# A change to a kernel

A Trainium2 kernel in Tile for eight cores. Each change is traced through the code before it is run; then its result is given, and at the end why.

## The inputs

From the reference program:

~~~python
kernel_name = 'mk_decoder_postln_d1_seqx_r8_ee6d6b'
~~~

The reference program's inputs, by name, type and shape, before any split over the cores:

~~~text
x: bfloat16 [2, 512, 128]
ctx_1024: bfloat16 [2, 154, 128]
L0_attn_Wq: bfloat16 [128, 128]
L0_attn_Wk: bfloat16 [128, 128]
L0_attn_Wv: bfloat16 [128, 128]
L0_attn_Wf: bfloat16 [128, 16]
L0_attn_Wbet: bfloat16 [128, 16]
L0_attn_Wo: bfloat16 [128, 128]
L0_attn_delta: bfloat16 [16]
L0_attn_lamb_params: bfloat16 [128]
L0_attn_norm_weight: bfloat16 [128]
L0_attn_gate_w1: bfloat16 [128, 8]
L0_attn_gate_w2: bfloat16 [8, 128]
L0_xattn_Wq: bfloat16 [128, 128]
L0_xattn_bq: bfloat16 [128]
L0_xattn_Wk: bfloat16 [128, 128]
L0_xattn_bk: bfloat16 [128]
L0_xattn_Wv: bfloat16 [128, 128]
L0_xattn_bv: bfloat16 [128]
L0_xattn_Wo: bfloat16 [128, 128]
L0_xattn_bo: bfloat16 [128]
L0_ffn_keys: bfloat16 [16, 128]
L0_ffn_w1: bfloat16 [16, 512, 128]
L0_ffn_b1: bfloat16 [16, 512]
L0_ffn_w2: bfloat16 [16, 128, 512]
L0_ffn_b2: bfloat16 [16, 128]
L0_ffn_rw: bfloat16 [16, 128]
L0_ffn_rb: bfloat16 [16]
~~~

## The kernel

This version passes the check below.

~~~python
import contextlib
import ml_dtypes
import numpy as np
import concourse.bass as bass
import concourse.tile as tile
from concourse import mybir
BF = mybir.dt.bfloat16
F32 = mybir.dt.float32
AF = mybir.ActivationFunctionType
OP = mybir.AluOpType
AX = mybir.AxisListType.X
P = 128
H = 16
DH = 8
NEG = -30000.0
NK = 154
DUM = (2, 2, 2, 3, 2)
LEAD = 4
WARM = (3, 1, 1, 9, 2, 1, 3, 0, 1, 4)
SPLIT = (0, 3, 6, 9, 12, 15, 16)
NCH = 20
EXP = 16
def input_shard_spec():
    return {
        "x": ("core_a", None, None),
        "ctx_1024": ("core_a", None, None),
    }
def _tables():
    idx = np.arange(P)
    ident = (idx[:, None] == idx[None, :]).astype(np.float32)
    le = (idx[:, None] <= idx[None, :]).astype(np.float32)
    gt = (idx[:, None] > idx[None, :]).astype(np.float32)
    neg = np.where(idx[None, :] < idx[:, None], NEG, 0.0)
    block = (idx[:, None] // DH == (np.arange(256)[None, :] // 16)).astype(np.float32)
    ones = np.ones((P, P), np.float32)
    tail = np.zeros((P, 4), np.float32)
    own = np.zeros((P, NCH, 2), np.float32)
    for c in range(NCH):
        for a in range(2):
            own[:, c, a] = (P * c + idx) // NK == (P * c) // NK + a
    hm = (idx[:, None] // DH == np.arange(H)[None, :]).astype(np.float32)
    had = np.array([[1.0]])
    while had.shape[0] < P:
        had = np.block([[had, had], [had, -had]])
    msel = np.repeat((idx[:, None] % DH == np.arange(DH)[None, :]).astype(np.float32), 16, axis=1)
    bf = np.concatenate([ident, le, gt, neg, block, ones, -ident, msel, ones / P, tail, hm, had, own.reshape(P, 2 * NCH)], axis=1).astype(ml_dtypes.bfloat16)
    rowsel = (idx[:, None] % DH == np.arange(DH)[None, :]).astype(np.float32)
    hmask = (idx[:, None] // DH == np.arange(H)[None, :]).astype(np.float32)
    fp = np.concatenate([rowsel, hmask, ident], axis=1).astype(np.float32)
    per = np.zeros((8, P, 7), np.float32)
    for core in range(8):
        for j in range(3):
            live = j < core % 4
            per[core, :, j] = 1.0 if live else 0.0
            per[core, :, 4 + j] = 0.0 if live else NEG
    return bf, fp, per
def kernel(tc, ins, outs):
    nc = tc.nc
    V, S, G, T, SP = nc.vector, nc.scalar, nc.gpsimd, nc.tensor, nc.sync
    bf_np, fp_np, per_np = _tables()
    bfd = nc.inline_tensor(bf_np, name="tab_bf")
    fpd = nc.inline_tensor(fp_np, name="tab_fp")
    perd = nc.inline_tensor(per_np, name="tab_per")
    out = outs[0]
    with contextlib.ExitStack() as es:
        sb = es.enter_context(tc.sbuf_pool(name="sb", bufs=1))
        wk_ = es.enter_context(tc.sbuf_pool(name="wk", bufs=3))
        pp = es.enter_context(tc.psum_pool(name="pp", bufs=6))
        es.enter_context(nc.allow_low_precision(reason="bf16 products are summed in fp32 or are bf16 by design"))
        es.enter_context(nc.allow_non_contiguous_dma(reason="small strided parameter loads"))
        def bank(dtype=F32):
            return pp.tile([P, 512 if dtype == F32 else 1024], dtype, name="bank", tag="bank")
        with tc.manual_schedule(engines={V.engine, S.engine, T.engine, G.engine}):
            res = _layer(nc, tc, es, ins, (bfd, fpd, perd), sb, wk_, bank)
            every = sb.tile([P, 8 * P], BF, name="every")
            with tc.collective(replica_groups=[list(range(8))], shared_outs=[every[:]], sems=1) as cc:
                (recv,) = cc.sems
                cc.remote_dma_broadcast_einops(every[:], res[:], remote_sem=recv, repeat="R (a b) f -> S (R a) (b f)", sizes={"b": 8})
                cc.wait_inc(recv, 16, acquire=[every[:]])
        SP.dma_start(out=out[:, :, :].rearrange("b s d -> (b s d)").rearrange("(p f) -> p f", p=P), in_=every[:])
def _layer(nc, tc, es, ins, tabs, sb, wk_, bank):
        V, S, G, T, SP = nc.vector, nc.scalar, nc.gpsimd, nc.tensor, nc.sync
        bfd, fpd, perd = tabs
        xall = sb.tile([P, 4, P], BF, name="xall")
        xo = sb.tile([P, P], BF, name="xo")
        wall = sb.tile([P, 424], BF, name="wall")
        tb = sb.tile([P, 1300], BF, name="tb")
        idt = sb.tile([P, P], BF, name="idt")
        tf = sb.tile([P, 152], F32, name="tf")
        per = sb.tile([P, 7], F32, name="per")
        ident = idt[:]
        le = tb[:, 128:256]
        gt = tb[:, 256:384]
        negm = tb[:, 384:512]
        block = tb[:, 512:768]
        ones = tb[:, 768:896]
        nident = tb[:, 896:1024]
        avg = tb[:, 1152:1280]
        msel = tb[:, 1024:1152]
        hmb = tb[:, 1284:1300]
        rowsel = tf[:, 0:8]
        hmask = tf[:, 8:24]
        identf = tf[:, 24:152]
        xb = ins["x"][0]
        hadm = sb.tile([P, P + 2 * NCH], BF, name="hadm")
        had = hadm[:, 0:P]
        own = hadm[:, P:]
        wz = sb.tile([P, 512], BF, name="wz")
        V.memset(wz[:], 0.0)
        S.preload_act_table_set("natural_log_exp_and_others")
        pec = T.partition_id() % 4
        delta = sb.tile([P, H], BF, name="delta")
        lamp = sb.tile([P, P], BF, name="lamp")
        gw2 = sb.tile([8, P], BF, name="gw2")
        SP.dma_start(out=xall[:], in_=xb.rearrange("(c p) d -> p c d", p=P))
        S.dma_start(out=idt[:], in_=bfd[:, 0:128])
        SP.dma_start(out=wall[:, 384:400], in_=ins["L0_attn_Wf"][:, :])
        SP.dma_start(out=wall[:, 400:416], in_=ins["L0_attn_Wbet"][:, :])
        S.dma_start(out=tb[:, 1152:1300], in_=bfd[:, 1152:1300])
        G.dma_start(out=lamp[:], in_=ins["L0_attn_lamb_params"][:].rearrange("(o n) -> o n", o=1).broadcast_to([P, P]))
        G.dma_start(out=delta[:], in_=ins["L0_attn_delta"][:].rearrange("(o n) -> o n", o=1).broadcast_to([P, H]))
        S.dma_start(out=wall[:, 128:256], in_=ins["L0_attn_Wk"][:, :])
        SP.dma_start(out=wall[:, 256:384], in_=ins["L0_attn_Wv"][:, :])
        G.dma_start(out=wall[:, 0:128], in_=ins["L0_attn_Wq"][:, :])
        SP.dma_start(out=tb[:, 0:1152], in_=bfd[:, 0:1152])
        pid = SP.partition_id()
        SP.dma_start(out=per[:], in_=perd[bass.ds(pid, 1), :, :].rearrange("o p c -> (o p) c"))
        w1T = [sb.tile([P, 4, 512], BF, name=f"w1T{e}") for e in range(4)]
        w2T = [sb.tile([P, 4, 512], BF, name=f"w2T{e}") for e in range(4)]
        def load_w1(e4):
            SP.dma_start_transpose(out=w1T[e4][:].rearrange("p e f -> p (e f)"), in_=ins["L0_ffn_w1"][4 * e4 : 4 * e4 + 4].rearrange("e f d -> (e f) d"))
        def load_w2(e4):
            SP.dma_start_transpose(out=w2T[e4][:], in_=ins["L0_ffn_w2"][4 * e4 : 4 * e4 + 4].rearrange("e d f -> (e d) f"))
        SP.dma_start(out=tf[:], in_=fpd[:, :])
        SP.dma_start(out=wall[:, 416:424], in_=ins["L0_attn_gate_w1"][:, :])
        SP.dma_start(out=gw2[:], in_=ins["L0_attn_gate_w2"][:, :])
        cx0 = sb.tile([P, P], BF, name="cx0")
        cx1 = sb.tile([26, P], BF, name="cx1")
        SP.dma_start(out=cx0[:], in_=ins["ctx_1024"][0][0:128, :])
        SP.dma_start(out=cx1[:], in_=ins["ctx_1024"][0][128:154, :])
        xw = sb.tile([P, 4, P], BF, name="xw")
        for n_, nm in ((1, "Wk"), (2, "Wv")):
            SP.dma_start(out=xw[:, n_], in_=ins["L0_xattn_" + nm][:, :])
        xbc = sb.tile([P, 3], BF, name="xbc")
        for n_, nm in ((1, "bk"), (2, "bv")):
            G.dma_start(out=xbc[:, n_ : n_ + 1], in_=ins["L0_xattn_" + nm][:].rearrange("(p o) -> p o", o=1))
        SP.dma_start(out=xo[:], in_=xb[bass.ds((pid % 4) * P, P), :])
        for n_, nm in ((0, "Wq"), (3, "Wo")):
            SP.dma_start(out=xw[:, n_], in_=ins["L0_xattn_" + nm][:, :])
        Wo = sb.tile([P, P], BF, name="Wo")
        SP.dma_start(out=Wo[:], in_=ins["L0_attn_Wo"][:, :])
        nw = sb.tile([P, 1], BF, name="nw")
        SP.dma_start(out=nw[:], in_=ins["L0_attn_norm_weight"][:].rearrange("(p o) -> p o", o=1))
        bo = sb.tile([P, P], BF, name="bo")
        SP.dma_start(out=bo[:], in_=ins["L0_xattn_bo"][:].rearrange("(o n) -> o n", o=1).broadcast_to([P, P]))
        keys = sb.tile([16, P], BF, name="keys")
        rw = sb.tile([16, P], BF, name="rw")
        rb = sb.tile([16, 1], BF, name="rb")
        SP.dma_start(out=keys[:], in_=ins["L0_ffn_keys"][:, :])
        SP.dma_start(out=rw[:], in_=ins["L0_ffn_rw"][:, :])
        SP.dma_start(out=rb[:], in_=ins["L0_ffn_rb"][:].rearrange("(p o) -> p o", o=1))
        b2 = sb.tile([P, P], BF, name="b2")
        V.memset(b2[:], 0.0)
        SP.dma_start(out=b2[0:16], in_=ins["L0_ffn_b2"][:, :])
        SP.dma_start(out=hadm[:], in_=bfd[:, 1300 : 1428 + 2 * NCH])
        bo_c = sb.tile([P, 1], BF, name="bo_c")
        SP.dma_start(out=bo_c[:], in_=ins["L0_xattn_bo"][:].rearrange("(p o) -> p o", o=1))
        for e4 in range(4):
            load_w1(e4)
        for e4 in range(4):
            load_w2(e4)
        eps6 = sb.tile([P, 1], F32, name="eps6")
        eps5 = sb.tile([P, 1], F32, name="eps5")
        V.memset(eps6[:], 1e-6)
        V.memset(eps5[:], 1e-5)
        mhalf = sb.tile([P, 1], F32, name="mhalf")
        V.memset(mhalf[:], -0.5)
        onesf = sb.tile([16, P], F32, name="onesf")
        V.memset(onesf[:], 1.0)
        vt9 = sb.tile([P, NCH, 2, 9], BF, name="vt9")
        V.memset(vt9[:], 1.0)
        p1 = sb.tile([P, NCH * P], BF, name="p1")
        V.memset(p1[:, H * NK :], 0.0)
        def warm(n, cols=512, after=None):
            wp = bank()
            lhs = wz[:, 0:128] if after is None else after
            for _ in range(n):
                T.matmul(wp[0 : lhs.shape[1], 0:cols], lhsT=lhs, rhs=wz[:, 0:cols], start=True, stop=True)
        warm(4)
        xT = sb.tile([P, 4, P], BF, name="xT")
        tp0 = bank(BF)
        T.transpose(tp0[:, 0:128], xall[:].rearrange("p c d -> p (c d)")[:, bass.ds(pec * P, P)], ident)
        for j in range(3):
            T.transpose(tp0[:, 128 * (j + 1) : 128 * (j + 2)], xall[:, j], ident)
        V.tensor_copy(xT[:], tp0[:, 0:512].rearrange("p (c t) -> p c t", c=4))
        kvpool = tc.psum_pool(name="kvp", bufs=1)
        kvc = kvpool.__enter__()
        kb_ = kvc.tile([P, 4, P], F32, name="kb_")
        vb_ = kvc.tile([P, 4, P], F32, name="vb_")
        zb = bank()
        z4 = zb[:, 0:128].rearrange("p (c n) -> p c n", c=4)
        for c in range(4):
            T.matmul(z4[:, c], lhsT=xT[:, c], rhs=wall[:, 384:416], start=(c == 0), stop=False, skip_group_check=True)
        T.matmul(z4[:, :, 0:16], lhsT=avg, rhs=delta[:].rearrange("p (o h) -> p o h", o=1).broadcast_to([P, 4, 16]), start=False, stop=True, skip_group_check=True)
        kTb = bank()
        ssb = bank()
        qb = ssb[:, 256:384]
        T.matmul(kTb[:], lhsT=wall[:, 128:256], rhs=xT[:].rearrange("p c t -> p (c t)"), start=True, stop=True)
        for c in range(4):
            T.matmul(kb_[:, c], lhsT=xT[:, c], rhs=wall[:, 128:256], start=(c == 0), stop=(c == 3), skip_group_check=True)
        for c in range(4):
            T.matmul(vb_[:, c], lhsT=xT[:, c], rhs=wall[:, 256:384], start=(c == 0), stop=(c == 3), skip_group_check=True)
        T.matmul(qb, lhsT=xT[:, 0], rhs=wall[:, 0:128], start=True, stop=True, skip_group_check=True)
        T.matmul(ssb[:, 128:256], lhsT=wall[:, 0:128], rhs=xT[:, 0], start=True, stop=True, skip_group_check=True)
        sqT = sb.tile([P, 5, P], BF, name="sqT")
        def norms(c0, c1):
            for c in range(c0, c1):
                T.matmul(ssb[:, 16 * c : 16 * c + 16], lhsT=sqT[:, c], rhs=hmb, start=True, stop=True, skip_group_check=True)
        lam = sb.tile([P, P], F32, name="lam")
        lam2 = sb.tile([P, P], F32, name="lam2")
        S.activation(lam[:], lamp[:], AF.Abs)
        S.activation(lam[:], lam[:], AF.Exp, scale=-1.0)
        G.tensor_scalar(out=lam2[:], in0=lamp[:], scalar1=0.0, scalar2=0.25, op0=OP.max, op1=OP.add)
        S.activation(lam[:], lam[:], AF.Ln, bias=1.0)
        G.tensor_tensor(out=lam[:], in0=lam[:], in1=lam2[:], op=OP.add)
        az = sb.tile([P, 4, 32], F32, name="az")
        lnk = sb.tile([P, 5, 16], F32, name="lnk")
        kraw = sb.tile([P, 4, P], BF, name="kraw")
        kT3 = kTb[:].rearrange("p (c t) -> p c t", c=4)
        S.activation(az[:], z4, AF.Abs)
        S.activation(az[:], az[:], AF.Exp, scale=-1.0)
        S.activation(sqT[:, 0:2], kT3[:, 0:2], AF.Square)
        S.activation(az[:], az[:], AF.Ln, bias=1.0)
        S.activation(sqT[:, 2:4], kT3[:, 2:4], AF.Square)
        norms(0, 4)
        S.activation(lnk[:, 0:4], ssb[:, 0:64].rearrange("p (c h) -> p c h", c=4), AF.Ln, bias=eps6[:, 0:1])
        S.activation(kraw[:], kb_[:], AF.Copy)
        ls = sb.tile([P, 4, 32], F32, name="ls")
        V.scalar_tensor_tensor(out=ls[:], in0=z4, scalar=0.0, in1=az[:], op0=OP.min, op1=OP.subtract)
        mlf = sb.tile([P, 3, 16], BF, name="mlf")
        V.tensor_tensor(out=mlf[:], in0=ls[:, 1:4, 0:16], in1=per[:, 0:3].rearrange("p (c o) -> p c o", o=1).broadcast_to([P, 3, 16]), op=OP.mult)
        lbm = sb.tile([P, 4, 16], F32, name="lbm")
        G.tensor_tensor(out=lbm[:], in0=ls[:, :, 16:32], in1=per[:, 3:7].rearrange("p (c o) -> p c o", o=1).broadcast_to([P, 4, 16]), op=OP.add)
        L = sb.tile([P, H, P], BF, name="L")
        def lop(eng, h):
            if eng is S:
                S.activation(L[:, h], le, AF.Copy, scale=ls[:, 0, h : h + 1])
            elif eng is V:
                V.tensor_scalar(out=L[:, h], in0=le, scalar1=ls[:, 0, h : h + 1], scalar2=None, op0=OP.mult)
            else:
                G.tensor_scalar(out=L[:, h], in0=le, scalar1=ls[:, 0, h : h + 1], scalar2=1.0, op0=OP.mult, op1=OP.mult)
        X = sb.tile([P, 4, 16, 2], F32, name="X")
        rps = bank()
        for h in (2, 5, 4, 8):
            lop(G, h)
        S.activation(sqT[:, 4], ssb[:, 128:256], AF.Square)
        for h in (0, 13, 14):
            lop(S, h)
        for j in range(3):
            o = rps[:, 16 * j : 16 * j + 16]
            T.matmul(o, lhsT=gt, rhs=mlf[:, j], start=(j == 0), stop=(j == 2), skip_group_check=True)
            for jj in range(j + 1, 3):
                T.matmul(o, lhsT=ones, rhs=mlf[:, jj], start=False, stop=(jj == 2), skip_group_check=True)
        dsb = []
        for b in range(4):
            ds_ = bank()
            T.matmul(ds_[:], lhsT=ident, rhs=negm.rearrange("p (o t) -> p o t", o=1).broadcast_to([P, 4, P]), start=True, stop=False)
            dsb.append(ds_)
        norms(4, 5)
        lop(V, 1)
        lop(V, 3)
        V.scalar_tensor_tensor(out=X[:, :, :, 1], in0=lnk[:, 0:4], scalar=-0.5, in1=lbm[:], op0=OP.mult, op1=OP.add)
        lop(V, 6)
        V.tensor_tensor(out=X[:, 1:4, :, 1], in0=X[:, 1:4, :, 1], in1=rps[:, 0:48].rearrange("p (c h) -> p c h", c=3), op=OP.add)
        lop(V, 7)
        V.scalar_tensor_tensor(out=X[:, :, :, 0], in0=lnk[:, 0:4], scalar=-0.5, in1=X[:, :, :, 1], op0=OP.mult, op1=OP.add)
        S.activation(X[:, 1:4], X[:, 1:4], AF.Exp)
        S.activation(X[:, 0], X[:, 0], AF.Exp)
        for h in (9, 10, 11, 12):
            lop(V, h)
        kvs = sb.tile([P, 4, H, 2, 8], BF, name="kvs")
        G.tensor_tensor(
            out=kvs[:, 1:4, :, 0].rearrange("p c h i -> p (c h) i"), in0=kraw[:, 1:4].rearrange("p c (h i) -> p (c h) i", i=8),
            in1=X[:, 1:4, :, 0:1].rearrange("p c h o -> p (c h) o").broadcast_to([P, 48, 8]), op=OP.mult)
        lfrep = sb.tile([P, H, 8], BF, name="lfrep")
        G.tensor_copy(lfrep[:], ls[:, 0, 0:16].rearrange("p (h o) -> p h o", o=1).broadcast_to([P, H, 8]))
        rq = sb.tile([P, 16], F32, name="rq")
        D = sb.tile([P, H, P], BF, name="D")
        for b in range(4):
            if b == 3:
                V.tensor_tensor(
                    out=kvs[:, 1:4, :, 1].rearrange("p c h i -> p (c h) i"), in0=vb_[:, 1:4].rearrange("p c (h i) -> p (c h) i", i=8),
                    in1=X[:, 1:4, :, 1:2].rearrange("p c h o -> p (c h) o").broadcast_to([P, 48, 8]), op=OP.mult)
                V.tensor_tensor(out=kvs[:, 0, :, 0], in0=kraw[:, 0].rearrange("p (h i) -> p h i", i=8), in1=X[:, 0, :, 0:1].broadcast_to([P, H, 8]), op=OP.mult)
                V.tensor_tensor(out=kvs[:, 0, :, 1], in0=vb_[:, 0].rearrange("p (h i) -> p h i", i=8), in1=X[:, 0, :, 1:2].broadcast_to([P, H, 8]), op=OP.mult)
                sps = bank()
                for j in range(3):
                    T.matmul(sps[:, 0:256], lhsT=kraw[:, j + 1], rhs=kvs[:, j + 1].rearrange("p h a i -> p (h a i)"), start=(j == 0), stop=(j == 2))
            T.matmul(dsb[b][:], lhsT=gt, rhs=L[:, 4 * b : 4 * b + 4], start=False, stop=True)
            for _ in range(DUM[b]):
                T.matmul(rps[:, 256:512], lhsT=wz[:, 0:128], rhs=wz[:, 0:256], start=True, stop=True, skip_group_check=True)
            S.activation(D[:, 4 * b : 4 * b + 4], dsb[b][:].rearrange("p (h t) -> p h t", h=4), AF.Exp)
            if b == 0:
                lop(S, 15)
        eps_ = bank()
        T.matmul(eps_[:, 0:128], lhsT=lfrep[:].rearrange("p h i -> p (h i)"), rhs=le, start=True, stop=True)
        E = sb.tile([P, P], BF, name="E")
        S.activation(E[:], eps_[:, 0:128], AF.Exp)
        S.activation(lnk[:, 4], ssb[:, 64:80], AF.Ln, bias=eps6[:, 0:1])
        S.activation(rq[:], lnk[:, 4], AF.Exp, scale=-0.5)
        hps = [bank() for _ in range(4)]
        for _ in range(DUM[4]):
            T.matmul(hps[0][:], lhsT=wz[:, 0:128], rhs=wz[:], start=True, stop=True, skip_group_check=True)
        U = sb.tile([P, H, 8, 16], BF, name="U")
        def uop(eng, h0, h1):
            n = h1 - h0
            eng.tensor_tensor(
                out=U[:, h0:h1], in0=kraw[:, 0, 8 * h0 : 8 * h1].rearrange("p (h i o) -> p h i o", i=8, o=1).broadcast_to([P, n, 8, 16]),
                in1=kvs[:, 0, h0:h1].rearrange("p h a j -> p h (a j)").rearrange("p h (o j) -> p h o j", o=1).broadcast_to([P, n, 8, 16]), op=OP.mult)
        M = sb.tile([P, H, 8, 16], BF, name="M")
        smask = sb.tile([P, 256], BF, name="smask")
        def mop(hb):
            V.tensor_tensor(
                out=M[:, hb : hb + 4], in0=smask[:].rearrange("p (h o j) -> p h o j", o=1, j=16)[:, hb : hb + 4].broadcast_to([P, 4, 8, 16]),
                in1=msel.rearrange("p (o i j) -> p o i j", o=1, i=8).broadcast_to([P, 4, 8, 16]), op=OP.mult)
        Mm = sb.tile([P, H, 9, 8], F32, name="Mm")
        W = sb.tile([P, H, 8, 9, 8], F32, name="W")
        uop(G, 6, 8)
        uop(G, 8, 12)
        uop(G, 12, 16)
        uop(V, 0, 4)
        V.tensor_tensor(out=smask[:], in0=sps[:, 0:256], in1=block, op=OP.mult)
        mop(0)
        uop(V, 4, 6)
        mop(4)
        mop(8)
        mop(12)
        S.activation(Mm[:, :, 8, 0], qb.rearrange("p (h i) -> p h i", i=8)[:, :, 0], AF.Copy)
        S.activation(W[:, :, 1:8, 8, 0], qb.rearrange("p (h i) -> p h i", i=8)[:, :, 1:8], AF.Copy)
        Hb = sb.tile([P, H, 8, 8], F32, name="Hb")
        Hg = sb.tile([P, H, 8, 8], BF, name="Hg")
        def du(b):
            for hh in range(4):
                h = 4 * b + hh
                T.matmul(hps[b][:, 128 * hh : 128 * hh + 128], lhsT=D[:, h], rhs=U[:, h].rearrange("p i j -> p (i j)"), start=(hh == 0), stop=False, skip_group_check=True)
        def em(b):
            T.matmul(hps[b][:], lhsT=E[:], rhs=M[:, 4 * b : 4 * b + 4].rearrange("p h i j -> p (h i j)"), start=False, stop=True, skip_group_check=True)
            h4 = hps[b][:].rearrange("p (h i j) -> p h i j", h=4, i=8)
            S.activation(Mm[:, 4 * b : 4 * b + 4, 0:8, 0], h4[:, :, :, 0], AF.Copy)
            S.activation(W[:, 4 * b : 4 * b + 4, 1:8, 0:8, 0].rearrange("p h j r -> p h r j"), h4[:, :, :, 1:8], AF.Copy)
        lam3 = lam[:].rearrange("p (h i) -> p h i", i=8)
        def ridge(h0, h1):
            wd = W[:, h0:h1].rearrange("p h j r s -> p h (j r s)")[:, :, 80:576:80]
            G.tensor_tensor(out=wd, in0=wd, in1=lam3[:, h0:h1, 1:8], op=OP.add)
        du(0)
        em(0)
        du(1)
        em(1)
        ridge(0, 8)
        du(2)
        em(2)
        du(3)
        em(3)
        ridge(8, 16)
        for b in range(4):
            h4 = hps[b][:].rearrange("p (h i j) -> p h i j", h=4, i=8)
            S.activation(Hb[:, 4 * b : 4 * b + 4].rearrange("p h j i -> p h i j"), h4[:, :, :, 8:16], AF.Copy, scale=-1.0)
        kvpool.__exit__(None, None, None)
        pt = es.enter_context(tc.psum_pool(name="pt", bufs=2))
        gps = bank()
        T.matmul(gps[0:8, 0:128], lhsT=wall[:, 416:424], rhs=xT[:, 0], start=True, stop=True)
        g1 = sb.tile([8, P], BF, name="g1")
        S.activation(g1[:], gps[0:8, 0:128], AF.Copy)
        cps = bank(BF)
        T.transpose(cps[:, 0:128], cx0[:], ident)
        T.transpose(cps[:, 128:154], cx1[:], ident[0:26, 0:26])
        cxT = sb.tile([P, 2, NK], BF, name="cxT")
        S.activation(cxT[:], cps[:, 0:NK].rearrange("p (o k) -> p o k", o=1).broadcast_to([P, 2, NK]), AF.Copy)
        gps2 = bank()
        T.matmul(gps2[:, 0:128], lhsT=g1[:], rhs=gw2[:], start=True, stop=True)
        gz = sb.tile([P, P], F32, name="gz")
        ga = sb.tile([P, P], F32, name="ga")
        S.activation(gz[:], gps2[:, 0:128], AF.Relu, scale=-1.0)
        S.activation(ga[:], gps2[:, 0:128], AF.Abs)
        sc = 1.0 / np.sqrt(8.0)
        bks = sb.tile([P, 1], F32, name="bks")
        G.tensor_scalar(out=bks[:], in0=xbc[:, 1:2], scalar1=float(sc), scalar2=1.0, op0=OP.mult, op1=OP.mult)
        kps = bank()
        T.matmul(kps[:, 0:NK], lhsT=xw[:, 1], rhs=cxT[:, 0], start=True, stop=True)
        kT = sb.tile([P, NK], F32, name="kT")
        S.activation(kT[:], kps[:, 0:NK], AF.Identity, bias=bks[:, 0:1], scale=float(sc))
        S.activation(ga[:], ga[:], AF.Exp, scale=-1.0)
        kbk = sb.tile([P, H, NK], BF, name="kbk")
        vt = sb.tile([P, NCH, 2, 9], BF, name="vt")
        bvb = sb.tile([P, P], BF, name="bvb")
        bob = sb.tile([P, P], BF, name="bob")
        nwf = sb.tile([P, 1], F32, name="nwf")
        Wo2 = sb.tile([P, P], BF, name="Wo2")
        WoT = sb.tile([P, 2, P], BF, name="WoT")
        Woh = sb.tile([P, 2, P], BF, name="Woh")
        Wqh = sb.tile([P, P], BF, name="Wqh")
        w1h = sb.tile([P, EXP, 512], BF, name="w1h")
        k2 = sb.tile([16, P], F32, name="k2")
        ks = sb.tile([16, 1], F32, name="ks")
        hid = sb.tile([16, 16], BF, name="hid")
        cst = sb.tile([16, 1], F32, name="cst")
        cd = sb.tile([16, 16], F32, name="cd")
        constb = sb.tile([P, 16], F32, name="constb")
        wrT = sb.tile([P, 16], F32, name="wrT")
        wrN = sb.tile([P, 2, 16], BF, name="wrN")
        wrF = sb.tile([P, 16], F32, name="wrF")
        wrH = sb.tile([P, 2, 16], BF, name="wrH")
        x1h = sb.tile([P, P], BF, name="x1h")
        x2h = sb.tile([P, P], BF, name="x2h")
        def kb_mask(eng, h):
            if eng is S:
                S.activation(kbk[:, h], kT[:], AF.Copy, scale=hmask[:, h : h + 1])
            else:
                G.tensor_scalar(out=kbk[:, h], in0=kT[:], scalar1=hmask[:, h : h + 1], scalar2=1.0, op0=OP.mult, op1=OP.mult)
        def heads_of(c):
            return (P * c) // NK, (min(P * (c + 1), H * NK) - 1) // NK + 1
        def values():
            vps = bank()
            cxr = cxT[:].rearrange("p a k -> p (a k)")
            for c in range(NCH):
                h0 = heads_of(c)[0]
                n = min(16, P - 8 * h0)
                T.matmul(vps[:, 16 * c : 16 * c + n], lhsT=cxr[:, (P * c) % NK : (P * c) % NK + P], rhs=xw[:, 2, 8 * h0 : 8 * h0 + n], start=(c == 0), stop=(c == NCH - 1), skip_group_check=True)
            T.matmul(vps[:, 16 * NCH - 8 : 16 * NCH], lhsT=wz[:, 0:128], rhs=wz[:, 0:8], start=False, stop=True, skip_group_check=True)
            S.activation(vt9[:, :, :, 0:8], vps[:, 0 : 16 * NCH].rearrange("p (c a i) -> p c a i", a=2, i=8), AF.Copy)
            S.activation(ga[:], ga[:], AF.Ln, bias=1.0)
        def gate_sum():
            G.tensor_tensor(out=gz[:], in0=gz[:], in1=ga[:], op=OP.add)
        def gate_exp():
            S.activation(gz[:], gz[:], AF.Exp, scale=-1.0)
        def gate_q():
            g3 = gz[:].rearrange("p (h i) -> p h i", i=8)
            G.tensor_tensor(out=g3, in0=g3, in1=rq[:].rearrange("p (h o) -> p h o", o=1).broadcast_to([P, H, 8]), op=OP.mult)
        def gate_fold(h0, h1):
            G.tensor_tensor(out=Hg[:, h0:h1], in0=Hb[:, h0:h1], in1=gz[:].rearrange("p (h i o) -> p h i o", i=8, o=1)[:, h0:h1].broadcast_to([P, h1 - h0, 8, 8]), op=OP.mult)
        def out_weights():
            S.activation(nwf[:], nw[:], AF.Copy)
            S.activation(k2[:], keys[:], AF.Square, accum_out=ks[:])
            S.activation(Wo2[:], Wo[:], AF.Copy, scale=nwf[:, 0:1])
            S.activation(hid[:], ident[0:16, 0:16], AF.Copy, scale=0.5)
            wot = bank(BF)
            T.transpose(wot[:, 0:128], xw[:, 3], ident)
            T.transpose(wot[:, 128:256], Wo2[:], ident)
            S.activation(WoT[:], wot[:, 0:256].rearrange("p (a n) -> p a n", a=2), AF.Copy)
        def out_weights_h():
            woh = bank()
            T.matmul(woh[:, 0:128], lhsT=WoT[:, 0], rhs=had, start=True, stop=False, skip_group_check=True)
            T.matmul(woh[:, 128:256], lhsT=WoT[:, 1], rhs=had, start=False, stop=False, skip_group_check=True)
            T.matmul(woh[:, 256:384], lhsT=had, rhs=xw[:, 0], start=False, stop=True, skip_group_check=True)
            S.activation(Woh[:], woh[:, 0:256].rearrange("p (a n) -> p a n", a=2), AF.Copy)
            S.activation(Wqh[:], woh[:, 256:384], AF.Copy, scale=1.0 / P)
        def up_weights(e):
            t_ = bank()
            T.matmul(t_[:], lhsT=had, rhs=w1T[e // 4][:, e % 4], start=True, stop=True)
            S.activation(w1h[:, e], t_[:], AF.Copy, scale=1.0 / P)
        def spread():
            G.tensor_tensor(out=vt[:], in0=vt9[:], in1=own.rearrange("p (c a u) -> p c a u", a=2, u=1).broadcast_to([P, NCH, 2, 9]), op=OP.mult)
            G.tensor_copy(bvb[:], xbc[:, 2:3].broadcast_to([P, P]))
            G.tensor_copy(bob[:], bo_c[:].broadcast_to([P, P]))
        def router_a():
            G.memset(x1h[:, 0:1], 1.0)
            G.memset(x2h[:, 0:1], 1.0)
            G.tensor_tensor(out=cst[:], in0=rb[:], in1=ks[:], op=OP.subtract)
            G.tensor_scalar(out=cd[:], in0=identf[0:16, 0:16], scalar1=cst[:, 0:1], scalar2=0.5, op0=OP.mult, op1=OP.mult)
        def router_b(wps):
            T.matmul(wps[:, 0:16], lhsT=keys[:], rhs=ident[0:16, 0:16], start=True, stop=False, skip_group_check=True)
            T.matmul(wps[:, 0:16], lhsT=rw[:], rhs=hid[:], start=False, stop=True, skip_group_check=True)
            T.matmul(wps[:, 16:32], lhsT=onesf[:], rhs=cd[:], start=True, stop=True, skip_group_check=True)
        def router_e(wps):
            S.activation(wrT[:], wps[:, 0:16], AF.Copy)
            S.activation(wrN[:, 0], wrT[:], AF.Copy)
            S.activation(constb[:], wps[:, 16:32], AF.Copy)
            G.tensor_tensor(out=wrN[:, 1], in0=wrT[:], in1=wrN[:, 0], op=OP.subtract)
        def router_c(wps):
            for k in range(2):
                T.matmul(wps[:, 32:48], lhsT=had, rhs=wrN[:, k], start=(k == 0), stop=(k == 1), skip_group_check=True)
        def router_f(wps):
            S.activation(wrF[:], wps[:, 32:48], AF.Copy, scale=1.0 / P)
            S.activation(wrF[0:1], wps[0:1, 32:48], AF.Copy, scale=0.0)
            S.activation(wrH[:, 0], wrF[:], AF.Copy)
            G.tensor_tensor(out=wrH[:, 1], in0=wrF[:], in1=wrH[:, 0], op=OP.subtract)
        masks = [(lambda h=h: kb_mask(G, h)) for h in range(H)]
        work = [values, out_weights, out_weights_h]
        for e in range(EXP):
            work.append(lambda e=e: up_weights(e))
        work.insert(8, gate_sum)
        work.insert(11, gate_exp)
        work += [gate_q, lambda: gate_fold(0, 8), lambda: gate_fold(8, 16), router_a]
        for h in range(4, 7):
            work += [masks[h], (lambda h=h: kb_mask(S, h + 4))]
        work += [masks[h] for h in (7, 11, 12, 13, 14, 15, 0, 1, 2, 3)]
        work.append(spread)
        Lp = sb.tile([P, H, 9, 8], F32, name="Lp")
        rd = sb.tile([P, H], F32, name="rd")
        tmp = sb.tile([P, H, 8], F32, name="tmp")
        xs = sb.tile([P, H, 8], BF, name="xs")
        pr = sb.tile([P, H, 8, 8], BF, name="pr")
        og = sb.tile([P, H, 8], F32, name="og")
        o2 = sb.tile([P, H, 8], F32, name="o2")
        om = sb.tile([P, H], F32, name="om")
        ob = sb.tile([P, H, 8], BF, name="ob")
        halves = ((0, 8), (8, 16))
        def solver(h0, h1):
            n_ = h1 - h0
            hs = slice(h0, h1)
            yield V.tensor_tensor(out=Mm[:, hs, 0, 0], in0=Mm[:, hs, 0, 0], in1=lam3[:, hs, 0], op=OP.add)
            for j in range(8):
                n = 9 - j
                if j:
                    yield V.tensor_tensor(
                        out=W[:, hs, j, j:9, j], in0=Lp[:, hs, j:9, j - 1], in1=Mm[:, hs, j, j - 1 : j].broadcast_to([P, n_, n]), op=OP.mult)
                    yield V.tensor_reduce(out=Mm[:, hs, j:9, j], in_=W[:, hs, j, j:9, 0 : j + 1], axis=AX, op=OP.add)
                yield V.reciprocal(rd[:, hs], Mm[:, hs, j, j])
                last = V.scalar_tensor_tensor(
                    out=Lp[:, hs, j + 1 : 9, j], in0=Mm[:, hs, j + 1 : 9, j], scalar=-1.0,
                    in1=rd[:, hs].rearrange("p (h o) -> p h o", o=1).broadcast_to([P, n_, 8 - j]), op0=OP.mult, op1=OP.mult)
                if j < 6:
                    q_ = j + 2
                    G.tensor_tensor(
                        out=W[:, hs, q_, q_:9, 1:q_], in0=Lp[:, hs, q_:9, 0 : q_ - 1],
                        in1=Mm[:, hs, q_, 0 : q_ - 1].rearrange("p h (o k) -> p h o k", o=1).broadcast_to([P, n_, 9 - q_, q_ - 1]), op=OP.mult)
                yield last
            for r in range(7, 0, -1):
                yield V.tensor_tensor(out=tmp[:, hs, 0:r], in0=Lp[:, hs, r, 0:r], in1=Lp[:, hs, 8, r : r + 1].broadcast_to([P, n_, r]), op=OP.mult)
                yield V.tensor_tensor(out=Lp[:, hs, 8, 0:r], in0=Lp[:, hs, 8, 0:r], in1=tmp[:, hs, 0:r], op=OP.add)
            yield V.tensor_copy(xs[:, hs], Lp[:, hs, 8, :])
            yield V.tensor_tensor(out=pr[:, hs], in0=Hg[:, hs], in1=xs[:, hs].rearrange("p h (o i) -> p h o i", o=1).broadcast_to([P, n_, 8, 8]), op=OP.mult)
            yield V.tensor_tensor(out=pr[:, hs, :, 0:4], in0=pr[:, hs, :, 0:4], in1=pr[:, hs, :, 4:8], op=OP.add)
            yield V.tensor_tensor(out=pr[:, hs, :, 0:2], in0=pr[:, hs, :, 0:2], in1=pr[:, hs, :, 2:4], op=OP.add)
            yield V.tensor_tensor(out=og[:, hs], in0=pr[:, hs, :, 0], in1=pr[:, hs, :, 1], op=OP.add)
            yield V.tensor_tensor(out=o2[:, hs], in0=og[:, hs], in1=og[:, hs], op=OP.mult)
            yield V.tensor_reduce(out=om[:, hs], in_=o2[:, hs], axis=AX, op=OP.add)
            S.activation(om[:, hs], om[:, hs], AF.Ln, bias=eps5[:, 0:1], scale=1.0 / 8)
            S.activation(om[:, hs], om[:, hs], AF.Exp, scale=-0.5)
            for _ in range(LEAD if h0 == 0 else 0):
                yield True
            yield V.tensor_tensor(out=ob[:, hs], in0=og[:, hs], in1=om[:, hs].rearrange("p (h o) -> p h o", o=1).broadcast_to([P, n_, 8]), op=OP.mult)
        streams = [solver(*hv) for hv in halves]
        for _ in range(LEAD):
            next(streams[0])
        ticks = 0
        while streams:
            streams = [g for g in streams if next(g, None) is not None]
            ticks += 1
            if ticks > 3 and work:
                work.pop(0)()
        assert not work
        SP.dma_start(out=w1h[0:1], in_=ins["L0_ffn_b1"][:, :].rearrange("(o e) f -> o e f", o=1))
        SP.dma_start(out=Wqh[0:1], in_=ins["L0_xattn_bq"][:].rearrange("(o n) -> o n", o=1))
        def rstd_of(ps, name):
            r_ = sb.tile([P, 1], F32, name=name)
            jk = sb.tile([P, P], BF, name="jk", tag="jk", bufs=2)
            S.activation(jk[:, 1:128], ps[:, 1:128], AF.Square, accum_out=r_[:])
            S.activation(r_[:], r_[:], AF.Ln, bias=eps5[:, 0:1], scale=1.0 / (P * P))
            S.activation(r_[:], r_[:], AF.Exp, scale=-0.5)
            return r_
        def transposed(src, name):
            t_ = bank(BF)
            T.transpose(t_[:, 0:128], src, ident)
            d_ = sb.tile([P, P], BF, name=name)
            V.tensor_copy(d_[:], t_[:, 0:128])
            return d_
        y1p = bank()
        T.matmul(y1p[:, 0:128], lhsT=xT[:, 0], rhs=had, start=True, stop=False)
        warm(WARM[9], after=xs[:, 0:8].rearrange("p h i -> p (h i)"))
        warm(WARM[3], after=xs[:].rearrange("p h i -> p (h i)"))
        warm(WARM[8], after=ob[:, 0:8].rearrange("p h i -> p (h i)"))
        obT = transposed(ob[:].rearrange("p h i -> p (h i)"), "obT")
        T.matmul(y1p[:, 0:128], lhsT=obT[:], rhs=Woh[:, 1], start=False, stop=True)
        aps = bank()
        T.matmul(aps[:, 0:128], lhsT=obT[:], rhs=Wo2[:], start=True, stop=True)
        wps = pt.tile([P, 512], F32, name="wps", tag="wt")
        router_b(wps)
        warm(WARM[0])
        r1 = rstd_of(y1p, "r1")
        S.activation(x1h[:, 1:128], y1p[:, 1:128], AF.Copy, scale=r1[:, 0:1])
        router_e(wps)
        y1 = sb.tile([P, P], F32, name="y1")
        V.tensor_tensor(out=y1[:], in0=aps[:, 0:128], in1=xo[:], op=OP.add)
        x1T = transposed(x1h[:], "x1T")
        m1 = sb.tile([P, 1], F32, name="m1")
        V.tensor_scalar(out=m1[:], in0=y1p[:, 0:1], scalar1=1.0 / P, scalar2=None, op0=OP.mult)
        x1 = sb.tile([P, P], F32, name="x1")
        V.tensor_scalar(out=x1[:], in0=y1[:], scalar1=m1[:, 0:1], scalar2=r1[:, 0:1], op0=OP.subtract, op1=OP.mult)
        x1r = sb.tile([P, P], F32, name="x1r")
        G.tensor_tensor(out=x1r[:], in0=x1[:], in1=bo[:], op=OP.add)
        warm(WARM[1])
        qps = bank()
        T.matmul(qps[:, 0:128], lhsT=Wqh[:], rhs=x1T[:], start=True, stop=True)
        qT = sb.tile([P, P], BF, name="qT")
        S.activation(qT[:], qps[:, 0:128], AF.Copy)
        warm(WARM[2])
        router_c(wps)
        router_f(wps)
        mx = sb.tile([P, H], BF, name="mx")
        pT = sb.tile([P, NCH, P], BF, name="pT")
        nb = len(SPLIT) - 1
        sbk = []
        def score(b):
            h0, h1 = SPLIT[b], SPLIT[b + 1]
            s_ = bank()
            T.matmul(s_[:, 0 : (h1 - h0) * NK], lhsT=qT[:], rhs=kbk[:, h0:h1], start=True, stop=False, skip_group_check=True)
            sbk.append(s_[:, 0 : (h1 - h0) * NK])
        ops_ = pt.tile([P, 512], F32, name="wt", tag="wt")
        ends = [h * NK // P for h in SPLIT[:-1]] + [NCH]
        def smax(b):
            V.tensor_reduce(out=mx[:, SPLIT[b] : SPLIT[b + 1]], in_=sbk[b].rearrange("p (h k) -> p h k", k=NK), axis=AX, op=OP.max)
        def sub(b):
            h0, h1 = SPLIT[b], SPLIT[b + 1]
            T.matmul(sbk[b], lhsT=nident, rhs=mx[:, h0:h1].rearrange("p (h o) -> p h o", o=1).broadcast_to([P, h1 - h0, NK]), start=False, stop=True, skip_group_check=True)
            S.activation(p1[:, h0 * NK : h1 * NK], sbk[b], AF.Exp)
        trp = {}
        def trans(b):
            t_ = bank(BF)
            for k, c in enumerate(range(ends[b], ends[b + 1])):
                T.transpose(t_[:, 128 * k : 128 * k + 128], p1[:, P * c : P * c + P], ident)
            trp[b] = t_
        def evac(b, eng):
            n0, n = ends[b], ends[b + 1] - ends[b]
            src = trp[b][:, 0 : 128 * n].rearrange("p (h t) -> p h t", t=P)
            if eng is S:
                S.activation(pT[:, n0 : n0 + n], src, AF.Copy)
            else:
                V.tensor_copy(pT[:, n0 : n0 + n], src)
        def pv(b):
            for c in range(ends[b], ends[b + 1]):
                h0, h1 = heads_of(c)
                T.matmul(
                    ops_[:, 9 * h0 : 9 * h1], lhsT=pT[:, c], rhs=vt[:, c, 0 : h1 - h0].rearrange("p a i -> p (a i)"),
                    start=(c == 0), stop=(c == NCH - 1), skip_group_check=True)
        for b in range(nb):
            score(b)
            smax(b)
            if b == 3:
                sub(0)
        sub(1)
        sub(2)
        trans(0)
        sub(3)
        trans(1)
        sub(4)
        sub(5)
        trans(2)
        evac(0, V)
        evac(1, V)
        trans(3)
        evac(2, V)
        pv(0)
        evac(3, V)
        trans(4)
        evac(4, V)
        pv(1)
        trans(5)
        evac(5, S)
        bps = bank()
        bph = bank()
        hpb = [bank() for _ in range(3)]
        epb = [bank() for _ in range(3)]
        def warm2(n, cols=512):
            for _ in range(n):
                T.matmul(epb[0][:, 0:cols], lhsT=wz[:, 0:128], rhs=wz[:, 0:cols], start=True, stop=True, skip_group_check=True)
        T.matmul(bps[:, 0:128], lhsT=bvb[:], rhs=xw[:, 3], start=True, stop=False)
        T.matmul(bph[:, 0:128], lhsT=bvb[:], rhs=Woh[:, 0], start=True, stop=False)
        T.matmul(bph[:, 0:128], lhsT=bob[:], rhs=had, start=False, stop=False)
        T.matmul(bph[:, 0:128], lhsT=ident, rhs=x1h[:], start=False, stop=False)
        pv(2)
        pv(3)
        pv(4)
        pv(5)
        o9 = ops_[:, 0:144].rearrange("p (h i) -> p h i", i=9)
        warm2(WARM[4])
        rs = sb.tile([P, H], F32, name="rs")
        V.reciprocal(rs[:], o9[:, :, 8])
        oc = sb.tile([P, H, 8], BF, name="oc")
        V.tensor_tensor(out=oc[:], in0=o9[:, :, 0:8], in1=rs[:].rearrange("p (h o) -> p h o", o=1).broadcast_to([P, H, 8]), op=OP.mult)
        ocT = transposed(oc[:].rearrange("p h i -> p (h i)"), "ocT")
        warm2(WARM[5])
        T.matmul(bph[:, 0:128], lhsT=ocT[:], rhs=Woh[:, 0], start=False, stop=True)
        T.matmul(bps[:, 0:128], lhsT=ocT[:], rhs=xw[:, 3], start=False, stop=True)
        warm2(WARM[6])
        r2 = rstd_of(bph, "r2")
        y2 = sb.tile([P, P], F32, name="y2")
        V.tensor_tensor(out=y2[:], in0=bps[:, 0:128], in1=x1r[:], op=OP.add)
        y2s = sb.tile([P, 2, P], BF, name="y2s")
        V.tensor_copy(y2s[:, 0], bph[:, 0:128])
        V.tensor_tensor(out=y2s[:, 1], in0=bph[:, 0:128], in1=y2s[:, 0], op=OP.subtract)
        m2 = sb.tile([P, 1], F32, name="m2")
        V.tensor_scalar(out=m2[:], in0=bph[:, 0:1], scalar1=-1.0, scalar2=1.0 / P, op0=OP.add, op1=OP.mult)
        V.tensor_scalar(out=x2h[:, 1:128], in0=bph[:, 1:128], scalar1=r2[:, 0:1], scalar2=None, op0=OP.mult)
        S.preload_act_table(AF.Gelu)
        tfp = pt.tile([P, 512], F32, name="wtf", tag="wt")
        hpb.append(pt.tile([P, 512], F32, name="wt", tag="wt"))
        tbf = tfp[:, 256:512].bitcast(BF)
        x2T = sb.tile([P, P], BF, name="x2T")
        ybf = epb[1][:, 256:384].bitcast(BF)
        hTs = {}
        def gelu(e):
            hTs[e] = wk_.tile([P, 4, P], BF, name="hT", bufs=5)
            S.activation(hTs[e][:], hpb[e % 4][:].rearrange("p (k t) -> p k t", k=4), AF.Gelu)
        def ffn1(e, act=True):
            hp = hpb[e % 4]
            for ft in range(4):
                T.matmul(hp[:, 128 * ft : 128 * ft + 128], lhsT=w1h[:, e, 128 * ft : 128 * ft + 128], rhs=x2T[:], start=(ft == 0), stop=(ft == 3), skip_group_check=True)
            if act:
                gelu(e)
        def ep_of(e):
            return epb[e % 3][:, 0:128]
        def ffn2(e):
            for ft in range(4):
                T.matmul(ep_of(e), lhsT=hTs[e][:, ft], rhs=w2T[e // 4][:, ft, 128 * (e % 4) : 128 * (e % 4) + 128], start=(ft == 0), stop=(ft == 3), skip_group_check=True)
        gt_ = sb.tile([P, 16], F32, name="gt_")
        gb = sb.tile([P, P], BF, name="gb")
        G.memset(gb[:], 0.0)
        acc = [sb.tile([P, P], F32, name=f"acc{k}") for k in range(2)]
        def accum(e):
            a = acc[e % 2]
            if e == 1:
                V.tensor_scalar(out=a[:], in0=ep_of(e), scalar1=gt_[:, e : e + 1], scalar2=None, op0=OP.mult)
            else:
                V.scalar_tensor_tensor(out=a[:], in0=ep_of(e), scalar=gt_[:, e : e + 1], in1=(x2 if e == 0 else a)[:], op0=OP.mult, op1=OP.add)
            if e == 15:
                V.tensor_tensor(out=acc[0][:], in0=acc[0][:], in1=acc[1][:], op=OP.add)
        for k in range(2):
            T.transpose(ybf[:, 128 * k : 128 * k + 128], y2s[:, k], ident)
        warm2(WARM[7])
        y2T = sb.tile([P, 2, P], BF, name="y2T")
        V.tensor_copy(y2T[:], ybf[:, 0:256].rearrange("p (a t) -> p a t", a=2))
        T.transpose(tbf[:, 256:384], x2h[:], ident)
        lps = epb[2][:, 0:16]
        T.matmul(lps, lhsT=y2T[:, 0], rhs=wrH[:, 0], start=True, stop=False, skip_group_check=True)
        T.matmul(lps, lhsT=y2T[:, 0], rhs=wrH[:, 1], start=False, stop=False, skip_group_check=True)
        T.matmul(lps, lhsT=y2T[:, 1], rhs=wrH[:, 0], start=False, stop=True, skip_group_check=True)
        V.tensor_copy(x2T[:], tbf[:, 256:384])
        lg = sb.tile([P, 16], F32, name="lg")
        V.scalar_tensor_tensor(out=lg[:], in0=lps, scalar=r2[:, 0:1], in1=constb[:], op0=OP.mult, op1=OP.add)
        t8 = sb.tile([P, 8], F32, name="t8")
        V.max(out=t8[:], in_=lg[:])
        th = sb.tile([P, 16], F32, name="th")
        S.activation(th[:], lg[:], AF.Tanh, bias=t8[:, 0:1], scale=-1.0)
        ffn1(0)
        ffn1(1)
        x2 = sb.tile([P, P], F32, name="x2")
        V.tensor_scalar(out=x2[:], in0=y2[:], scalar1=m2[:, 0:1], scalar2=r2[:, 0:1], op0=OP.subtract, op1=OP.mult)
        V.tensor_scalar(out=th[:], in0=th[:], scalar1=1.0, scalar2=None, op0=OP.add)
        mask = sb.tile([P, 16], F32, name="mask")
        V.tensor_scalar(out=mask[:], in0=lg[:], scalar1=t8[:, 3:4], scalar2=None, op0=OP.is_ge)
        V.reciprocal(th[:], th[:])
        gm = sb.tile([P, 16], F32, name="gm")
        den = sb.tile([P, 1], F32, name="den")
        V.scalar_tensor_tensor(out=gm[:], in0=th[:], scalar=0.5, in1=mask[:], op0=OP.subtract, op1=OP.mult, accum_out=den[:])
        ffn1(2)
        V.reciprocal(den[:], den[:])
        V.tensor_scalar(out=gt_[:], in0=gm[:], scalar1=den[:, 0:1], scalar2=None, op0=OP.mult)
        V.tensor_scalar(out=gb[:, 0:16], in0=gm[:], scalar1=den[:, 0:1], scalar2=None, op0=OP.mult)
        gT = sb.tile([P, P], BF, name="gT")
        for e in range(3, EXP + 3):
            if e < EXP:
                ffn1(e)
            if e == 7:
                T.transpose(tbf[:, 128:256], gb[:], ident)
                V.tensor_copy(gT[:], tbf[:, 128:256])
            if e == 9:
                T.matmul(tfp[:, 0:128], lhsT=gT[:], rhs=b2[:], start=True, stop=True, skip_group_check=True)
                V.tensor_tensor(out=acc[1][:], in0=tfp[:, 0:128], in1=acc[1][:], op=OP.add)
            ffn2(e - 3)
            accum(e - 3)
        S.preload_act_table_set("natural_log_exp_and_others")
        res = sb.tile([P, P], BF, name="res")
        st = sb.tile([P, 6], F32, name="st")
        mv = sb.tile([P, 2], F32, name="mv")
        V.bn_stats(out=st[:], in_=acc[0][:])
        V.bn_aggr(out=mv[:], in_=st[:])
        S.activation(mv[:, 1:2], mv[:, 1:2], AF.Ln, bias=eps5[:, 0:1])
        S.activation(mv[:, 1:2], mv[:, 1:2], AF.Exp, scale=-0.5)
        V.tensor_scalar(out=res[:], in0=acc[0][:], scalar1=mv[:, 0:1], scalar2=mv[:, 1:2], op0=OP.subtract, op1=OP.mult)
        return res
~~~

## The check

Each version is built for the chip and then run in the instruction-level simulator with its race detector on. The run must end, and the outputs must be finite and agree with the reference within bounds. A version can fail by a data race, a semaphore race, a deadlock, NaN or inf, wrong values, a read of memory that it has not written, or a refusal by the build. The simulator fills memory that was never written with NaN and refuses most reads of bytes that still belong to an earlier tile. Tile gives a tile its slot at its first write; tiles of one tag take their slots in the order in which the code first writes them, while other ready work may be reordered; a deadlock over slots is found when the kernel is built.

## Change 1, to the kernel above

~~~diff
--- before.py
+++ after.py
@@ -254,7 +254,7 @@
         for h in (2, 5, 4, 8):
             lop(G, h)
         S.activation(sqT[:, 4], ssb[:, 128:256], AF.Square)
-        for h in (0, 13, 14):
+        for h in (0, 13):
             lop(S, h)
         for j in range(3):
             o = rps[:, 16 * j : 16 * j + 16]
@@ -278,13 +278,15 @@
         S.activation(X[:, 0], X[:, 0], AF.Exp)
         for h in (9, 10, 11, 12):
             lop(V, h)
+        lfrep = sb.tile([P, H, 8], BF, name="lfrep")
+        G.tensor_copy(lfrep[:], ls[:, 0, 0:16].rearrange("p (h o) -> p h o", o=1).broadcast_to([P, H, 8]))
         kvs = sb.tile([P, 4, H, 2, 8], BF, name="kvs")
         G.tensor_tensor(
             out=kvs[:, 1:4, :, 0].rearrange("p c h i -> p (c h) i"), in0=kraw[:, 1:4].rearrange("p c (h i) -> p (c h) i", i=8),
             in1=X[:, 1:4, :, 0:1].rearrange("p c h o -> p (c h) o").broadcast_to([P, 48, 8]), op=OP.mult)
-        lfrep = sb.tile([P, H, 8], BF, name="lfrep")
-        G.tensor_copy(lfrep[:], ls[:, 0, 0:16].rearrange("p (h o) -> p h o", o=1).broadcast_to([P, H, 8]))
         rq = sb.tile([P, 16], F32, name="rq")
+        E = sb.tile([P, P], BF, name="E")
+        eps_ = ssb[:, 384:512]
         D = sb.tile([P, H, P], BF, name="D")
         for b in range(4):
             if b == 3:
@@ -301,13 +303,11 @@
                 T.matmul(rps[:, 256:512], lhsT=wz[:, 0:128], rhs=wz[:, 0:256], start=True, stop=True, skip_group_check=True)
             S.activation(D[:, 4 * b : 4 * b + 4], dsb[b][:].rearrange("p (h t) -> p h t", h=4), AF.Exp)
             if b == 0:
+                lop(S, 14)
                 lop(S, 15)
-        eps_ = bank()
-        T.matmul(eps_[:, 0:128], lhsT=lfrep[:].rearrange("p h i -> p (h i)"), rhs=le, start=True, stop=True)
-        E = sb.tile([P, P], BF, name="E")
-        S.activation(E[:], eps_[:, 0:128], AF.Exp)
-        S.activation(lnk[:, 4], ssb[:, 64:80], AF.Ln, bias=eps6[:, 0:1])
-        S.activation(rq[:], lnk[:, 4], AF.Exp, scale=-0.5)
+            if b == 1:
+                T.matmul(eps_, skip_group_check=True, lhsT=lfrep[:].rearrange("p h i -> p (h i)"), rhs=le, start=True, stop=True)
+                S.activation(E[:], eps_, AF.Exp)
         hps = [bank() for _ in range(4)]
         for _ in range(DUM[4]):
             T.matmul(hps[0][:], lhsT=wz[:, 0:128], rhs=wz[:], start=True, stop=True, skip_group_check=True)
@@ -325,16 +325,18 @@
                 in1=msel.rearrange("p (o i j) -> p o i j", o=1, i=8).broadcast_to([P, 4, 8, 16]), op=OP.mult)
         Mm = sb.tile([P, H, 9, 8], F32, name="Mm")
         W = sb.tile([P, H, 8, 9, 8], F32, name="W")
-        uop(G, 6, 8)
+        uop(G, 5, 8)
         uop(G, 8, 12)
         uop(G, 12, 16)
         uop(V, 0, 4)
         V.tensor_tensor(out=smask[:], in0=sps[:, 0:256], in1=block, op=OP.mult)
+        uop(V, 4, 5)
         mop(0)
-        uop(V, 4, 6)
         mop(4)
         mop(8)
         mop(12)
+        S.activation(lnk[:, 4], ssb[:, 64:80], AF.Ln, bias=eps6[:, 0:1])
+        S.activation(rq[:], lnk[:, 4], AF.Exp, scale=-0.5)
         S.activation(Mm[:, :, 8, 0], qb.rearrange("p (h i) -> p h i", i=8)[:, :, 0], AF.Copy)
         S.activation(W[:, :, 1:8, 8, 0], qb.rearrange("p (h i) -> p h i", i=8)[:, :, 1:8], AF.Copy)
         Hb = sb.tile([P, H, 8, 8], F32, name="Hb")
~~~

### Trace

1. Hunks in the diff's order.
 - `for h in (0, 13)`: head 14 of `L` leaves the early ScalarE run.
 - `lfrep` and its GpSimd copy move above the large GpSimd `kvs` product. `E` is allocated earlier. `eps_` becomes `ssb[:, 384:512]`.
 - `lop(S, 14)` is added at `b == 0`, before `lop(S, 15)`.
 - One `bank()` of tag "bank" disappears. Its matmul and the `E` Exp move into `b == 1`. The `lnk[:, 4]` Ln and `rq` Exp leave that place.
 - `uop(G, 6, 8)` becomes `uop(G, 5, 8)`, and `uop(V, 4, 6)` becomes `uop(V, 4, 5)`, placed before `mop(0)`.
 - The Ln and Exp of `lnk[:, 4]` and `rq` reappear after `mop(12)`, ahead of the two `qb` copies.

2. `L` coverage and order. GpSimd writes heads 2, 5, 4, 8. ScalarE writes 0, 13, then 14 and 15 in the loop. VectorE writes 1, 3, 6, 7, 9 to 12. That is all sixteen, once each. Is 14 written before it is read? Its only reader is `lhsT=gt, rhs=L[:, 4 * b : 4 * b + 4]` with b = 3 (heads 12 to 15). The write is traced in trip 0, so the read-after-write edge goes from ScalarE to TensorE in the right direction.

3. Can the moved `lop(S, 14)` close a cycle? ScalarE order is now D0, lop 14, lop 15, D1, E, D2, D3. D0 waits for the b = 0 matmul, which needs heads 0 to 3: ScalarE 0 (earlier), VectorE 1 and 3, GpSimd 2. TensorE's b = 3 matmul waits for lop 14, which waits only for D0 and `ls`. Nothing leads back from D0 to b = 3, so the chain is acyclic.

4. The matmul at `b == 1` reads `lfrep` and `le`. GpSimd's compute queued before `lfrep` is `lam2`, `lam`, `lbm` and the four `lop`s. `lam` needs an early ScalarE Ln. `lfrep` itself needs `ls` from VectorE. None of these waits for a loop trip. The GpSimd `kvs` product, now behind `lfrep`, still waits for the `X[:, 1:4]` Exp, which ScalarE issues before D0. Its readers are the `sps` matmuls at b = 3, later in TensorE order. The new copy order holds.

5. What else lives in the bank of `ssb`? Columns 0:64 hold the norms of chunks 0 to 3, 64:80 the norm of `sqT[:, 4]`, 128:256 the transposed query product, 256:384 `qb`. `eps_` takes 384:512, which nothing named before. It is 128 fp32 columns ending exactly at 512, the bank's end, so the shape fits `E[:]` of 128.

6. Does `start=True` on `eps_` spoil live data in that bank? At that moment columns 64:80 (read later by Ln) and 256:384 (read later by the two `qb` copies) are still needed. The Trainium skill's PSUM page says that the first matmul of a group clears written bits over the whole 2 KiB bank and leaves the bytes; the harm comes only when an open group continues with a non-first matmul. Every matmul into `ssb` is a group of its own: `qb` with `start=True, stop=True`, the 128:256 product likewise, each call in `norms` likewise. No later matmul accumulates there, so the cleared bits change no value.

7. Could TensorE write `eps_` while another engine touches the same bank? Earlier readers are the ScalarE Ln of 0:64 and the Square of 128:256; later ones are the `E` Exp, the moved Ln and the `qb` copies, all ScalarE. All are accesses to one tile `ssb`, and Tile serialises same-bank pairs of two engines within a tensor. The Ln of 0:64 and Square are traced before the matmul, the rest after. In ScalarE order the earlier two come before D0, so the TensorE wait for them is satisfied without a loop. After `eps_`, TensorE writes no more to `ssb`. No overlap remains.

8. Slots of tag "bank", six of them, with two further banks in `kvp`. First writes run wp, tp0, zb, kTb, ssb, rps, dsb0 to dsb3, sps, hps0 to hps3. At dsb0 four are live (zb, kTb, ssb, rps), and dsb0 and dsb1 take the slots of wp and tp0. dsb2 and dsb3 wait for zb (last read by `ls`) and kTb (last read by the Square of 2:4), both issued earlier. Now ssb, rps and four dsb fill the pool. `sps` at b = 3 takes dsb0's slot or dsb1's, freed by D0 or D1.

9. `ssb` lives until the `qb` copies, which come after `hps[0]` is written. Is there room for four hps without it? Live then are `ssb` and `sps`, leaving 6 - 2 = 4: those of the other early dsb, dsb2, dsb3 and rps. They are freed by D1, D2, D3 and by the last dummy matmul into `rps[:, 256:512]`. ScalarE reaches D3 after the b = 3 matmul, which does not wait for any hps. The old text had `eps_` occupying a slot as well, so demand falls by one. In particular, `du(3)` need not wait for `ssb`. No slot cycle.

10. `E`: `em(b)` reads `lhsT=E[:]`, long after the Exp in trip 1. The trips b = 0, 2, 3 skip the block, so one write. Values are the same exponential of the prefix sum.

11. `uop` coverage: VectorE 0 to 3 and 4, GpSimd 5 to 7, 8 to 11, 12 to 15; every head once. For `uop(V, 4, 5)`, n = 1: `kraw[:, 0, 32:40]` rearranges to [P, 1, 8, 1] and broadcasts to [P, 1, 8, 16]; `kvs[:, 0, 4:5]` becomes [P, 1, 1, 16] and broadcasts alike; the output `U[:, 4:5]` is [P, 1, 8, 16]. For `uop(G, 5, 8)`, n = 3 and columns 40:64 give three heads. All operands are SBUF bf16, legal for GpSimd. `du(1)` reads heads 4 to 7, after both writers.

12. Does the GpSimd `uop` wait on something behind it? It needs `kvs[:, 0]` from VectorE, written inside b == 3 from `kraw`, `vb_` and X, whose Exp precedes D0. VectorE's `smask` needs `sps`, already computed by TensorE. Clear.

13. `lnk[:, 4]` and `rq` moved later: `norms(4, 5)` wrote 64:80 before the loop, and `rq` is first read in `gate_q`, far below. The in-place use of `lnk[:, 4]` touches no columns of `lnk[:, 0:4]`. Ln and Exp share the preloaded set, so only timing changes.

14. Weighing: no fault turned up. The riskiest new access is the `start=True` matmul into `ssb[:, 384:512]` while `qb` and 64:80 are still unread. It is closed by the single-matmul groups with `start=True, stop=True` in that bank and by the same-tile ordering against ScalarE. The forecast is a pass.

Verdict before the run: it passes the check (chance of passing: 94 in 100).

### Result

The version passed the check.

## Why change 1 passed

A near version deadlocked:

~~~text
concourse.bass_interp.DeadlockException: Deadlock detected!
Tile bank_283 (needed by I-284, InstMatmult from kernel.py::267) is waiting for a slot of tag 'bank' (without tag= or offset=, a tile's tag is its name) of pool 'pp' (bufs=6); all of that tag's slots are held by bank_220, bank_221, bank_263, bank_277, bank_279, bank_281.
If the tiles on a line above must be live at the same time, raise bufs= for their tag or give some of them another tag.
Core 0, ins I-285, InstMatmult from kernel.py::218 deadlocked waiting for instruction I-284, InstMatmult from kernel.py::267 to start in instruction I-285
[cut]
~~~

From that version to this one:

~~~diff
--- before.py
+++ after.py
@@ -287,5 +287,5 @@
         rq = sb.tile([P, 16], F32, name="rq")
         E = sb.tile([P, P], BF, name="E")
-        eps_ = kTb
+        eps_ = ssb[:, 384:512]
         D = sb.tile([P, H, P], BF, name="D")
         for b in range(4):
@@ -307,6 +307,6 @@
                 lop(S, 15)
             if b == 1:
-                T.matmul(eps_[:, 0:128], lhsT=lfrep[:].rearrange("p h i -> p (h i)"), rhs=le, start=True, stop=True)
-                S.activation(E[:], eps_[:, 0:128], AF.Exp)
+                T.matmul(eps_, skip_group_check=True, lhsT=lfrep[:].rearrange("p h i -> p (h i)"), rhs=le, start=True, stop=True)
+                S.activation(E[:], eps_, AF.Exp)
         hps = [bank() for _ in range(4)]
         for _ in range(DUM[4]):
~~~

The tight place is the six slots of tag `bank`. First writes run wp, tp0, zb, kTb, ssb, rps, then the four tiles of `dsb`. With `ssb` and `rps` still live, the four `dsb` tiles need every other slot, so wp, tp0, zb and kTb must all be released by instructions that do not wait behind the fourth `dsb` tile's first matmul. For kTb that is the Square of `kT3[:, 2:4]`, its last reader. `eps_ = ssb[:, 384:512]` keeps it so: it uses unused columns of a tile that stays live anyway for `qb`.

The near version had `eps_ = kTb`. The matmul and Exp at `b == 1` then became kTb's last uses, and that matmul stands behind all four `dsb` first matmuls on TensorE. The message lists six holders: by order of creation bank_220 and bank_221 are likely kTb and ssb, bank_263 rps, bank_277, bank_279 and bank_281 the first three `dsb` tiles, with bank_283 the fourth. The slot waits for the trip, and the trip for the slot. The message states the slot rule; the order comes from the code.

Sharing ssb's bank is sound because every matmul into it starts and stops its own group. The PSUM skill page says `first_mm` clears bits, not data.

The trace in hindsight. The forecast was right. Step 8 decided it: it lets dsb2 and dsb3 take the slots of zb and kTb, "both issued earlier", which is exactly what the near version broke by extending kTb's life. Step 9's count also holds: beside `ssb` and `sps`, four slots remain for the four `hps` tiles. Steps 5 to 7 close the new use of the `ssb` bank, where 384:512 is 128 fp32 columns ending at the bank's end. Step 8 overcounts when it calls four tiles live at dsb0: the last readers of zb and kTb, `ls` and the Square of 2:4, are traced before the first write of rps, so only ssb and rps still have uses ahead. Step 13 also speaks of an in-place use of `lnk[:, 4]`, but its Ln reads `ssb[:, 64:80]` and its Exp writes `rq`. Neither slip changes a conclusion. The run settles the slot doubts of steps 8 and 9 for this build, and that the simulator accepts the shared bank; the chip was not run.

To carry over. When a scratch result is moved into an existing PSUM tile, check whether that extends the tile's last use past a later first write on the same queue that needs its slot; a tile that must stay live anyway adds no such wait.
